# Pre-LayerNorm grouped-query attention with FP8-rounded feed-forward and residual

A Trainium2 kernel in Tile, and a series of changes to it. Each change is traced through the code, then its result is given.

The kernel handles 8 blocks of 512 tokens. Keys, values and queries are projected, keys and queries are rotated and stacked as high and low halves, and attention then runs 64 units of 256 queries for four heads, each in four rounds of four key chunks. Two double-bank PSUM tiles carry the scores on, each to every second chunk, by adding key differences, ScalarE takes the exponentials, GpSimd and accumulating DMAs fold probabilities into partial sums, and PE accumulates outputs and denominators. Row maxima of the next unit's scores are computed one unit ahead in three rotating banks, one of which `bank` can lend to background work. That work (projections, output products, second norm, weight rounding) sits in generator jobs that `fill` and `advance` step, while Tile's tracked dependencies and tag slots order every engine and DMA.

## The inputs

The reference program's inputs, by name, type and shape:

~~~text
L0_attn_x: float32 [2, 2048, 512]
L0_attn_wq: float32 [512, 512]
L0_attn_bq: float32 [512]
L0_attn_wk: float32 [512, 64]
L0_attn_bk: float32 [64]
L0_attn_wv: float32 [512, 64]
L0_attn_bv: float32 [64]
L0_attn_wo: float32 [512, 512]
L0_attn_bo: float32 [512]
L0_ffn_weight: bfloat16 [512, 512]
~~~

## The kernel

This version passes the check below.

~~~python
from contextlib import ExitStack
import concourse.bass as bass
import concourse.tile as tile
from concourse import bass_isa, mybir
from concourse._compat import with_exitstack
from concourse.masks import make_identity
F32 = mybir.dt.float32
F32R = mybir.dt.float32r
BF16 = mybir.dt.bfloat16
U32 = mybir.dt.uint32
AF = mybir.ActivationFunctionType
ALU = mybir.AluOpType
AX = mybir.AxisListType
P = 128
HEADS = 16
GROUPS = 2
HD = 32
TB = 512
NT = TB // P
EPS = 1e-5
E4M3_MAX = 448.0
@with_exitstack
def preln_attn_fp8_ffn_kernel(
    ctx: ExitStack,
    tc: tile.TileContext,
    x: bass.AP,
    wq: bass.AP,
    bq: bass.AP,
    wk: bass.AP,
    bk: bass.AP,
    wv: bass.AP,
    bv: bass.AP,
    wo: bass.AP,
    bo: bass.AP,
    w_ffn: bass.AP,
    cos_t: bass.AP,
    sin_t: bass.AP,
    rot_t: bass.AP,
    out: bass.AP,
):
    nc = tc.nc
    B, S, D = x.shape
    NB = S // TB
    NTS = S // P
    NKB = S // TB
    DC = D // P
    NBLK = B * NB
    QUADS = HEADS // 4
    KD = GROUPS * HD
    SCALE = 1.0 / HD
    HB = 256
    HT = HB // P
    HALVES = TB // HB
    ROUND = 4
    ROUNDS = NTS // ROUND
    LEAD = 4
    ON_PE, ON_DVE, OTHER = "PE", "DVE", "other"
    LATER = "later"
    BACK = HB
    const = ctx.enter_context(tc.tile_pool(name="const", bufs=1))
    xpool = ctx.enter_context(tc.tile_pool(name="x", bufs=3))
    keys = ctx.enter_context(tc.tile_pool(name="keys", bufs=1))
    wide = ctx.enter_context(tc.tile_pool(name="wide", bufs=1))
    ppool = ctx.enter_context(tc.tile_pool(name="p", bufs=4))
    papool = ctx.enter_context(tc.tile_pool(name="pa", bufs=5))
    w2 = ctx.enter_context(tc.tile_pool(name="w2", bufs=6))
    cs = ctx.enter_context(tc.tile_pool(name="cs", bufs=1))
    small = ctx.enter_context(tc.tile_pool(name="small", bufs=4))
    dram = ctx.enter_context(tc.tile_pool(name="dram", bufs=1, space=bass.MemoryType.DRAM))
    ps_t = ctx.enter_context(tc.tile_pool(name="ps_t", bufs=1, space=bass.MemoryType.PSUM))
    ps_s = ctx.enter_context(tc.tile_pool(name="ps_s", bufs=1, space=bass.MemoryType.PSUM))
    ps_av = ctx.enter_context(tc.tile_pool(name="ps_av", bufs=1, space=bass.MemoryType.PSUM))
    def t2(name, dtype=F32):
        return w2.tile([P, TB], dtype, tag="w2", name=name)
    spread = [0]
    S_BANKS = 3
    s_next = [0]
    lent = [S_BANKS - 1]
    def s_bank():
        if s_next[0] == lent[0]:
            s_next[0] = (s_next[0] + 1) % S_BANKS
        tag = f"s{s_next[0]}"
        s_next[0] = (s_next[0] + 1) % S_BANKS
        return tag
    def bank(name, dtype=F32):
        shape = [P, TB * 4 // mybir.dt.size(dtype)] if dtype != F32 else [P, TB]
        if attending[0]:
            if lent[0] is None:
                lent[0] = s_next[0]
            return ps_s.tile(shape, dtype, tag=f"s{lent[0]}", name=name)
        if name[:2] in ("pk", "pq"):
            pool, tag = (ps_av, "av") if name[1] == "k" else (ps_s, f"s{S_BANKS - 1}")
            return pool.tile(shape, dtype, tag=tag, name=name)
        spread[0] += 1
        return ps_t.tile(shape, dtype, tag="EO"[spread[0] % 2], name=name)
    def give_back():
        if attending[0]:
            lent[0] = None
    x_in = x.rearrange("b (n t p) d -> (b n) p t d", t=NT, p=P)
    y_out = out.rearrange("b (n t p) d -> (b n) p t d", t=NT, p=P)
    def load_x(n, name):
        t = xpool.tile([P, NT, D], F32, tag="x", name=f"x_{name}_{n}")
        nc.sync.dma_start(t, x_in[n])
        return t
    x_kv = {0: load_x(0, "kv")}
    wkv_sb = const.tile([P, DC, 2 * KD], F32, tag="wkv", name="wkv_sb")
    nc.scalar.dma_start(wkv_sb[:, :, :KD], wk.rearrange("(c p) n -> p c n", p=P))
    nc.scalar.dma_start(wkv_sb[:, :, KD:], wv.rearrange("(c p) n -> p c n", p=P))
    bkv_sb = const.tile([2 * KD, 1], F32, tag="bkv", name="bkv_sb")
    bq_sb = const.tile([P, DC], F32, tag="bq", name="bq_sb")
    with nc.allow_non_contiguous_dma(reason="biases onto partitions"):
        nc.scalar.dma_start(bkv_sb[:KD], bk.rearrange("(p o) -> p o", o=1))
        nc.scalar.dma_start(bkv_sb[KD:], bv.rearrange("(p o) -> p o", o=1))
    rot_sb = const.tile([P, P], F32, tag="rot", name="rot_sb")
    nc.scalar.dma_start(rot_sb, rot_t)
    attending = [False]
    def load_tables(n):
        blk = n % NB
        if attending[0]:
            csb = cs.tile([P, 2, TB], F32, tag="cs", name=f"cs_{n}")
        else:
            csb = papool.tile([P, 2, TB], F32, tag="pa", name=f"cs_{n}")
        nc.sync.dma_start(csb[:, 0, :], cos_t[:, blk * TB : (blk + 1) * TB])
        nc.sync.dma_start(csb[:, 1, :], sin_t[:, blk * TB : (blk + 1) * TB])
        return csb
    tables = {0: load_tables(0)}
    x_kv[1] = load_x(1, "kv")
    wq_sb = const.tile([P, DC, D], F32, tag="wq", name="wq_sb")
    nc.scalar.dma_start(wq_sb, wq.rearrange("(c p) n -> p c n", p=P))
    with nc.allow_non_contiguous_dma(reason="biases onto partitions"):
        nc.scalar.dma_start(bq_sb, bq.rearrange("(c p) -> p c", p=P))
    tables[1] = load_tables(1)
    x_kv[2] = load_x(2, "kv")
    wo_sb = const.tile([P, DC, D], F32, tag="wo", name="wo_sb")
    bo_sb = const.tile([P, D], F32, tag="bo", name="bo_sb")
    ident = const.tile([P, P], F32, tag="ident", name="ident")
    make_identity(nc, ident)
    ident_bf = const.tile([P, P], BF16, tag="ident_bf", name="ident_bf")
    nc.vector.tensor_copy(ident_bf, ident)
    neg_half = const.tile([P, NT], F32, tag="neg_half", name="neg_half")
    nc.gpsimd.memset(neg_half, -0.5)
    ones = const.tile([P, HD], F32, tag="ones", name="ones")
    nc.gpsimd.memset(ones, 1.0)
    sel = const.tile([P, 4, P], F32R, tag="sel", name="sel")
    nc.gpsimd.memset(sel.bitcast(F32), 0.0)
    for j in range(4):
        nc.gpsimd.memset(sel[j * HD : j * HD + 2, j, :].bitcast(F32), -1.0)
    mrow = const.tile([P, HB], F32R, tag="mrow", name="mrow")
    nc.gpsimd.memset(mrow.bitcast(F32), 0.0)
    def layernorm_stats(src, mean, rstd, name, tiles=range(NT)):
        stats = small.tile([P, NT, 6], F32, tag="stats", name=f"stats_{name}")
        mv = small.tile([P, NT, 2], F32, tag="mv", name=f"mv_{name}")
        for i in tiles:
            yield ON_DVE
            nc.vector.bn_stats(stats[:, i, :], src[:, i, :])
            nc.vector.bn_aggr(mv[:, i, :], stats[:, i, :])
        at = slice(tiles[0], tiles[-1] + 1)
        var = small.tile([P, NT], F32, tag="var", name=f"var_{name}")
        nc.vector.tensor_scalar(var[:, at], mv[:, at, 1], EPS, None, ALU.add)
        nc.vector.tensor_copy(mean[:, at], mv[:, at, 0])
        nc.gpsimd.tensor_tensor(rstd[:, at], var[:, at], neg_half[:, at], ALU.pow)
        if attending[0]:
            yield LATER
    def quantized_scale(amax, scale, inv, name):
        across = bank(f"across_{name}")
        nc.tensor.transpose(across[:1, :P], amax, ident)
        whole = small.tile([1, 1], F32, tag="whole", name=f"whole_{name}")
        nc.vector.tensor_reduce(whole, across[:1, :P], AX.X, ALU.max)
        give_back()
        down = bank(f"down_{name}")
        nc.tensor.matmul(down[:, :1], sel[:1, 0, :].bitcast(F32), whole, start=True, stop=True)
        nc.vector.tensor_scalar(scale, down[:, :1], -1.0 / E4M3_MAX, 1e-12, ALU.mult, ALU.max)
        give_back()
        nc.vector.reciprocal(inv, scale)
    def round_e4m3(dst, v, magic):
        nc.vector.tensor_scalar(
            magic.bitcast(U32), v.bitcast(U32), 0x7F800000, None, ALU.bitwise_and
        )
        nc.vector.tensor_scalar(magic, magic, 2.0**-6, 1.5 * 2.0**20, ALU.max, ALU.mult)
        yield ON_DVE
        nc.vector.tensor_tensor(v, v, magic, ALU.add)
        nc.vector.tensor_tensor(dst, v, magic, ALU.subtract)
    def halves(src, rows, name):
        hi = t2(f"hi_{name}", F32R)
        lo = t2(f"lo_{name}", F32R)
        nc.scalar.copy(hi[:rows], src)
        nc.gpsimd.tensor_tensor(lo[:rows], src, hi[:rows].bitcast(F32), ALU.subtract)
        return hi, lo
    mean1 = const.tile([P, NBLK, NT], F32, tag="mean1", name="mean1")
    rstd1 = const.tile([P, NBLK, NT], F32, tag="rstd1", name="rstd1")
    def normalized(n, xt, xnT, name):
        def normalize(i):
            if attending[0]:
                xn = t2(f"xn_{name}_{i}")
            else:
                xn = ppool.tile([P, 2, TB], F32, tag="p", name=f"xn_{name}_{i}")[:, 0, :]
            nc.vector.tensor_scalar(
                xn,
                xt[:, i, :],
                mean1[:, n, i : i + 1],
                rstd1[:, n, i : i + 1],
                ALU.subtract,
                ALU.mult,
            )
            return xn
        for i in range(0, NT, 2):
            xn = {}
            for h in (i, i + 1):
                yield ON_DVE
                xn[h] = normalize(h)
            for h in (i, i + 1):
                yield ON_PE
                tp = bank(f"tp_{name}_{h}")
                for c in range(DC):
                    nc.tensor.transpose(
                        tp[:, c * P : (c + 1) * P], xn[h][:, c * P : (c + 1) * P], ident
                    )
                nc.scalar.copy(
                    xnT[:, :, h * P : (h + 1) * P], tp.rearrange("p (c t) -> p c t", c=DC)
                )
                give_back()
    def product(dst, lhs, rhs, chunks=DC):
        for c in range(chunks):
            yield ON_PE
            nc.tensor.matmul(dst, lhs(c), rhs(c), start=(c == 0), stop=(c == chunks - 1))
    sign = const.tile([P, 1], F32, tag="sign", name="sign")
    nc.vector.tensor_reduce(sign, rot_sb, AX.X, ALU.add)
    nc.vector.tensor_scalar(sign, sign, -1.0, None, ALU.mult)
    def swapped(q, rows, name):
        t = t2(f"sw_{name}")
        half = HD // 2
        for at in range(0, rows, half):
            to = at ^ half
            nc.sync.dma_start(t[to : to + half, :], q[at : at + half, :])
        return t
    def rotate(t, csb, rows):
        nc.vector.scalar_tensor_tensor(
            t[:rows], t[:rows], sign[:rows], csb[:rows, 1, :], ALU.mult, ALU.mult
        )
    def rotated(q, csb, name):
        yield ON_PE
        r = bank(f"r_{name}")
        nc.tensor.matmul(r, rot_sb, q, start=True, stop=True)
        yield ON_DVE
        u = t2(f"u_{name}")
        nc.vector.tensor_tensor(u, r, csb[:, 1, :], ALU.mult)
        return u
    def rope(dst, q, u, rows, csb):
        nc.gpsimd.tensor_tensor(q[:rows], q[:rows], csb[:rows, 0, :], ALU.mult)
        nc.gpsimd.tensor_tensor(dst, u[:rows], q[:rows], ALU.add)
    stacked = {
        what: keys.tile([P, GROUPS, S], F32R, tag=what, name=what) for what in ("kS", "dkS")
    }
    halves_far = {
        (what, b): dram.tile([KD, 2, S], F32, tag=f"{what}_far_{b}", name=f"{what}_far_{b}")
        for what in ("kS", "dkS")
        for b in range(B)
    }
    vX = {}
    kx = const.tile([KD, BACK + TB], F32, tag="kx", name="kx")
    def stack(dst, src):
        for r, part in enumerate(src):
            nc.sync.dma_start(dst(slice(r * HD, (r + 1) * HD)).bitcast(F32), part)
    def fetch_keys(what, b, g):
        far = halves_far[what, b]
        stack(
            lambda rows: stacked[what][rows, g, :],
            [far[g * HD : (g + 1) * HD, h, :] for h in (0, 0, 1, 1)],
        )
    xnT_far = {
        n: dram.tile([P, DC, TB], F32, tag=f"xnT_far_{n}", name=f"xnT_far_{n}")
        for n in range(1, NBLK)
    }
    def load_xnT(n):
        t = xpool.tile([P, DC, TB], F32, tag="x", name=f"xnT_q_{n}")
        nc.sync.dma_start(t, xnT_far[n])
        return t
    def project_kv(n, xt, xnT, csb):
        b, blk = divmod(n, NB)
        yield from layernorm_stats(xt, mean1[:, n, :], rstd1[:, n, :], f"1_{n}")
        yield from normalized(n, xt, xnT, f"kv_{n}")
        if n > 0:
            nc.sync.dma_start(xnT_far[n], xnT)
        if b not in vX:
            vX[b] = wide.tile([P, NTS, GROUPS, HD], F32, tag="vX", name=f"vX_{b}", bufs=2)
        pk = bank(f"pk_{n}")
        yield from product(pk, lambda c: wkv_sb[:, c, :], lambda c: xnT[:, c, :])
        if blk == 0:
            nc.gpsimd.memset(kx[:, :BACK], 0.0)
        else:
            nc.gpsimd.tensor_copy(kx[:, :BACK], kx[:, TB:])
        kv = t2(f"kv_{n}")
        nc.scalar.activation(kv, pk, AF.Identity, bias=bkv_sb)
        give_back()
        if attending[0]:
            u = swapped(kv, KD, f"k_{n}")
        else:
            u = yield from rotated(kv, csb, f"k_{n}")
        yield ON_PE
        tv = bank(f"tv_{n}")
        for i in range(NT):
            nc.tensor.transpose(tv[:, i * P : (i + 1) * P], kv[:, i * P : (i + 1) * P], ident)
        nc.scalar.copy(
            vX[b][:, blk * NT : (blk + 1) * NT, :, :].rearrange("p i g d -> p i (g d)"),
            tv.rearrange("p (i k) -> p i k", i=NT)[:, :, KD:],
        )
        give_back()
        if attending[0]:
            beside.insert(0, Job(stack_keys(n, kv, u, csb), due=step[0] + 2))
        else:
            yield from stack_keys(n, kv, u, csb)
    def stack_keys(n, kv, u, csb):
        b, blk = divmod(n, NB)
        if attending[0]:
            yield ON_DVE
            rotate(u, csb, KD)
        rope(kx[:, BACK:], kv, u, KD, csb)
        cols = slice(blk * TB, (blk + 1) * TB)
        for what in ("kS", "dkS"):
            yield OTHER
            if what == "kS":
                src = kx[:, BACK:]
            else:
                src = t2(f"dk_{n}")[:KD]
                nc.gpsimd.tensor_tensor(src, kx[:, BACK:], kx[:, :TB], ALU.subtract)
            if attending[0]:
                yield LATER
                yield OTHER
            far = halves_far[what, b]
            for h, part in enumerate(halves(src, KD, f"{what}_{n}")):
                nc.sync.dma_start(far[:, h, cols], part[:KD].bitcast(F32))
            if b == 0:
                far = far.rearrange("(g d) h t -> d h g t", g=GROUPS)
                stack(
                    lambda rows: stacked[what][rows, :, cols],
                    [far[:, h, :, cols] for h in (0, 0, 1, 1)],
                )
        keys_done.add(n)
    keys_done = set()
    q_raw = {}
    def project_q(n, xnT, csb):
        q = wide.tile([P, QUADS, TB], F32, tag="q", name=f"q_{n}", bufs=2)
        for m in range(QUADS):
            pq = bank(f"pq_{n}_{m}")
            yield from product(
                pq, lambda c, m=m: wq_sb[:, c, m * P : (m + 1) * P], lambda c: xnT[:, c, :]
            )
            raw = q[:, m, :]
            nc.scalar.activation(raw, pq, AF.Identity, bias=bq_sb[:, m : m + 1])
            give_back()
            if attending[0]:
                u = swapped(raw, P, f"q_{n}_{m}")
                beside.insert(0, Job(turn(n, m, raw, u, csb), due=step[0] + 2))
            else:
                u = yield from rotated(raw, csb, f"q_{n}_{m}")
                rope(raw, raw, u, P, csb)
                q_raw[n, m] = raw
    def turn(n, m, raw, u, csb):
        yield ON_DVE
        rotate(u, csb, P)
        rope(raw, raw, u, P, csb)
        q_raw[n, m] = raw
    quads = [(n, quad) for n in range(NBLK) for quad in range(QUADS)]
    units = [(k, half) for k in range(len(quads)) for half in range(HALVES)]
    qst = {}
    def stack_queries(k):
        n, quad = quads[k]
        hi, lo = halves(q_raw.pop((n, quad)), P, f"q_{n}_{quad}")
        qst[k] = wide.tile([P, 4, TB], F32R, tag="qst", name=f"qst_{k}", bufs=2)
        far = dram.tile([P, 2, TB], F32, tag=f"q_far_{k % 2}", name=f"q_far_{k}")
        for h, part in enumerate((hi, lo)):
            nc.sync.dma_start(far[:, h, :], part.bitcast(F32))
        far = far.rearrange("(j d) h t -> d h j t", j=4)
        stack(lambda rows: qst[k][rows, :, :], [far[:, h, :, :] for h in (0, 1, 0, 1)])
    def batch(k):
        return quads[k][0] // NB
    def group(k):
        return quads[k][1] // (QUADS // GROUPS)
    split = []
    def split_maxima():
        if split:
            mview, mx = split.pop()
            nc.vector.tensor_tensor(
                mview[:, :, :, 1], mx, mview[:, :, :, 0].bitcast(F32), ALU.subtract
            )
    def scores_for_maxima():
        for u, (k, half) in enumerate(units):
            part = small.tile([P, HT, 4, NKB], F32, tag="part", name=f"part_{u}", bufs=3)
            order = [(i, kb) for i in range(HT) for kb in range(NKB)]
            for i, kb in order if u else sorted(order, key=lambda at: at[1]):
                for j in range(4):
                    s = ps_s.tile([P, TB], F32, tag=s_bank(), name=f"s_{u}_{i}_{kb}_{j}")
                    at = (half * HT + i) * P
                    nc.tensor.matmul(
                        s,
                        qst[k][:, j, at : at + P],
                        stacked["kS"][:, group(k), kb * TB : (kb + 1) * TB],
                        start=True,
                        stop=True,
                    )
                    nc.vector.tensor_reduce(part[:, i, j, kb : kb + 1], s, AX.X, ALU.max)
                    if j == 1:
                        split_maxima()
                        yield u
                if (i, kb) == (HT - 1, NKB - 1):
                    mview = mrow.rearrange("p (i j r) -> p i j r", i=HT, j=4)
                    mx = small.tile([P, HT, 4], F32, tag="mx", name=f"mx_{u}")
                    nc.vector.tensor_reduce(mx, part, AX.X, ALU.max)
                    nc.scalar.copy(mview[:, :, :, 0], mx)
                    split.append((mview, mx))
                yield u
    maxima = {}
    def gather_maxima(u):
        split_maxima()
        tp = ps_s.tile([P, TB], F32, tag=s_bank(), name=f"mtp_{u}")
        for i in range(HT):
            nc.tensor.transpose(
                tp[:, i * P : (i + 1) * P], mrow[:, i * P : (i + 1) * P].bitcast(F32), ident
            )
        mT = wide.tile([P, HB], F32R, tag="mT", name=f"mT_{u}")
        nc.scalar.copy(mT, tp[:, :HB])
        maxima[u] = mT
    mean2 = const.tile([P, NBLK, NT], F32, tag="mean2", name="mean2")
    rstd2 = const.tile([P, NBLK, NT], F32, tag="rstd2", name="rstd2")
    amax2 = const.tile([P, NBLK * NT], F32, tag="amax2", name="amax2")
    y_far = [
        dram.tile([P, NT, D], F32, tag=f"y_far_{n}", name=f"y_far_{n}") for n in range(NBLK - 2)
    ]
    y_near = {}
    def add_bias(xt, i):
        nc.gpsimd.tensor_tensor(xt[:, i, :], xt[:, i, :], bo_sb, ALU.add)
    def add_output(n, xt, attn, i, dims=range(DC)):
        po = bank(f"po_{n}_{i}_{dims[0]}")
        yield from product(
            po,
            lambda c: attn[:, dims[c], i * P : (i + 1) * P],
            lambda c: wo_sb[:, dims[c], :],
            len(dims),
        )
        yield ON_DVE
        nc.vector.tensor_tensor(xt[:, i, :], po, xt[:, i, :], ALU.add)
        give_back()
    def second_norm(n, xt, tiles=range(NT)):
        yield from layernorm_stats(
            xt, mean2[:, n, :], rstd2[:, n, :], f"2_{n}_{tiles[0]}", tiles
        )
        ends = small.tile([P, NT, 2], F32, tag="ends", name=f"ends_{n}_{tiles[0]}")
        for i in tiles:
            for e, op in enumerate((ALU.max, ALU.min)):
                yield ON_DVE
                nc.vector.tensor_reduce(ends[:, i, e : e + 1], xt[:, i, :], AX.X, op)
        at = slice(tiles[0], tiles[-1] + 1)
        yield ON_DVE
        for e in range(2):
            end = ends[:, at, e]
            nc.vector.tensor_tensor(end, end, mean2[:, n, at], ALU.subtract)
            nc.vector.tensor_tensor(end, end, rstd2[:, n, at], ALU.mult)
        nc.vector.tensor_reduce(
            amax2[:, n * NT + tiles[0] : n * NT + tiles[-1] + 1],
            ends[:, at, :],
            AX.X,
            ALU.max,
            apply_absolute_value=True,
        )
    def finish_block(n, attn):
        yield OTHER
        xt = x_res.pop(n)
        for i in range(NT):
            add_bias(xt, i)
            yield from add_output(n, xt, attn, i)
        if n < len(y_far):
            nc.sync.dma_start(y_far[n], xt)
        else:
            y_near[n] = xt
        beside.append(Job(ending(second_norm(n, xt), f"res_{n}")))
        if n == NBLK - 2:
            fetch_y(0, xpool, "x")
            fetch_y(1, wide, "xnT")
            fetch_y(2, wide, "q", bufs=2)
            fetch_y(3, wide, "attn", bufs=2)
    def finish_most(n, xt, attn):
        for i in range(NT):
            add_bias(xt, i)
            yield from add_output(n, xt, attn, i, range(DC - 1))
    def finish_rest(n, xt, attn, half):
        tiles = range(half * HT, (half + 1) * HT)
        for i in tiles:
            yield from add_output(n, xt, attn, i, range(DC - 1, DC))
        beside.append(Job(second_norm(n, xt, tiles)))
        y_near[n] = xt
    def fetch_y(n, pool, tag, **more):
        y_near[n] = pool.tile([P, NT, D], F32, tag=tag, name=f"y_{n}", **more)
        nc.sync.dma_start(y_near[n], y_far[n])
    w_scale = const.tile([P, 1], F32, tag="w_scale", name="w_scale")
    wT = const.tile([P, DC, D], BF16, tag="wT", name="wT")
    def prepare_weight(w_all):
        w = [w_all[:, o, :] for o in range(DC)]
        wmax = small.tile([P, DC], F32, tag="wmax", name="wmax")
        for o in range(DC):
            yield ON_DVE
            nc.vector.tensor_reduce(
                wmax[:, o : o + 1], w[o], AX.X, ALU.max, apply_absolute_value=True
            )
        wmax1 = small.tile([P, 1], F32, tag="wmax1", name="wmax1")
        nc.vector.tensor_reduce(wmax1, wmax, AX.X, ALU.max)
        yield LATER
        yield ON_PE
        inv = const.tile([P, 1], F32, tag="winv", name="winv")
        quantized_scale(wmax1, w_scale, inv, "w")
        for o in range(DC):
            yield ON_DVE
            v = t2(f"w_scaled_{o}")
            nc.vector.tensor_scalar(v, w[o], inv, None, ALU.mult)
            magic = t2(f"w_magic_{o}")
            yield from round_e4m3(w[o], v, magic)
            yield ON_PE
            tp = bank(f"wtp_{o}", BF16)[:, :D].rearrange("p (c t) -> p c t", c=DC)
            for c in range(DC):
                nc.tensor.transpose(tp[:, c, :], w[o][:, c * P : (c + 1) * P], ident_bf)
            nc.scalar.copy(wT[:, :, o * P : (o + 1) * P], tp)
            give_back()
    def run(steps):
        for _ in steps:
            pass
    def wide_block(tag, name, bufs=1):
        return wide.tile([P, DC, TB], F32, tag=tag, name=name, bufs=bufs)
    def together(*runs):
        live = list(runs)
        while live:
            for steps, n in list(live):
                for _ in range(n):
                    if next(steps, "end") == "end":
                        live.remove((steps, n))
                        break
    def first(steps, n):
        for _ in range(n):
            if next(steps, "end") == "end":
                return
            yield
    FRONT = 1 + 3 * NT
    MIDDLE = DC + 1
    QUERIES = DC + 2
    scores = scores_for_maxima()
    PART = HT * 2
    with tc.manual_schedule():
        xnT = {
            0: wide_block("xnT", "xnT_kv_0"),
            1: wide_block("attn", "xnT_kv_1", 2),
            2: wide_block("attn", "xnT_kv_2", 2),
        }
        kv = {n: project_kv(n, x_kv[n], xnT[n], tables[n]) for n in (0, 1)}
        q0 = project_q(0, xnT[0], tables[0])
        run(first(kv[0], FRONT))
        together((kv[0], 1), (first(kv[1], FRONT), 2))
        x_kv[3] = load_x(3, "kv")
        kv[2] = project_kv(2, x_kv[2], xnT[2], load_tables(2))
        queries = first(q0, 1 + QUERIES)
        together((kv[1], 1), (queries, 1), (first(kv[2], FRONT), 2))
        assert (0, 0) in q_raw
        stack_queries(0)
        nc.sync.dma_start(wo_sb, wo.rearrange("(c p) n -> p c n", p=P))
        nc.sync.dma_start(bo_sb, bo.partition_broadcast(P))
        queries = first(q0, QUERIES)
        together((kv[2], 1), (queries, 1))
        kv[3] = project_kv(3, x_kv[3], wide_block("q", "xnT_kv_3", 2), load_tables(3))
        together((first(kv[3], FRONT), 2), (first(scores, PART), 1))
        together((first(kv[3], MIDDLE), 1), (first(scores, PART), 1))
        together((kv[3], 1), (first(scores, PART), 1))
        run(first(scores, PART))
        gather_maxima(0)
    attending[0] = True
    class Job:
        def __init__(self, steps, kind=None, due=0):
            self.steps = steps
            self.due = due
            self.kind = kind
            if kind is None:
                self.step()
        def step(self):
            self.kind = next(self.steps, None)
            if self.kind == LATER:
                self.due = step[0] + 1
                self.kind = next(self.steps)
    step = [0]
    queue = [Job(q0, ON_PE)]
    beside = []
    finishing = []
    attn_of = {}
    def fill(kind, pieces=1):
        for _ in range(pieces):
            able = [
                (jobs, job)
                for jobs, some in ((finishing, 1), (queue, 1), (beside, len(beside)))
                for job in jobs[:some]
                if job.kind in (kind, OTHER) and job.due <= step[0]
            ]
            if able:
                jobs, job = able[0]
                job.step()
                if job.kind is None:
                    jobs.remove(job)
    x_res = {}
    x_taken, x_done, x_asked = [], set(), set()
    def advance():
        for jobs in (queue, beside):
            if jobs:
                jobs[0].step()
                if jobs[0].kind is None:
                    jobs.pop(0)
    def take_x(name):
        while len(x_taken) >= 3 and x_taken[-3] not in x_done:
            advance()
        x_taken.append(name)
    def ending(steps, name):
        yield from steps
        x_done.add(name)
    def later(project, n, x, *makes):
        yield OTHER
        made = [make() for make in makes]
        csb = load_tables(n)
        yield from project(n, x, *made, csb)
    def enqueue(u):
        k, half = units[u]
        n, quad = quads[k]
        if half == 0 and quad == 0:
            if NB + n < NBLK:
                m = NB + n
                take_x(f"kv_{m}")
                make = lambda m=m: wide_block("xnT", f"xnT_kv_{m}")
                steps = later(project_kv, m, load_x(m, "kv"), make)
                queue.append(Job(ending(steps, f"kv_{m}")))
            if n + 1 < NBLK:
                take_x(f"q_{n + 1}")
                steps = later(project_q, n + 1, load_xnT(n + 1))
                queue.append(Job(ending(steps, f"q_{n + 1}")))
            if n == NBLK - 2:
                take_x("w")
                w_all = xpool.tile([P, DC, D], BF16, tag="x", name="w_ffn")
                nc.sync.dma_start(w_all, w_ffn.rearrange("(c p) k -> p c k", p=P))
                queue.append(Job(ending(prepare_weight(w_all), "w")))
        soon = len(queue) <= 2 and u % (QUADS * HALVES) > 0 or n == NBLK - 1
        free = len(x_taken) < 3 or x_taken[-3] in x_done
        if n > 0 and n - 1 not in x_asked and soon and (free or len(queue) <= 1):
            x_asked.add(n - 1)
            take_x(f"res_{n - 1}")
            x_res[n - 1] = load_x(n - 1, "res")
            if n == NBLK - 1:
                take_x(f"res_{n}")
                x_res[n] = load_x(n, "res")
        if n == NBLK - 1 and quad == 3 and half == 0:
            for m, what in ((4, "kS"), (5, "dkS")):
                y_near[m] = stacked[what][:, 0, :].bitcast(F32).rearrange(
                    "p (i d) -> p i d", i=NT
                )
                nc.sync.dma_start(y_near[m], y_far[m])
        if half == 0:
            if k + 1 < len(quads) and k + 1 not in qst:
                while quads[k + 1] not in q_raw:
                    advance()
                stack_queries(k + 1)
            b = batch(k)
            if b + 1 < B and n == (b + 1) * NB - 1:
                if quad == 2:
                    while (b + 2) * NB - 1 not in keys_done:
                        advance()
                    fetch_keys("kS", b + 1, 0)
                    fetch_keys("dkS", b + 1, 0)
            if b > 0 and n == b * NB and quad == 0:
                fetch_keys("kS", b, 1)
                fetch_keys("dkS", b, 1)
    def finish_heads(u, avs):
        k, half = units[u]
        n, quad = quads[k]
        both = w2.tile([P, 2, HB], F32, tag="w2", name=f"both_{u}")
        nc.scalar.copy(both, avs)
        for c in range(HB // P):
            yield ON_DVE
            piece = both[:, 1, c * P : (c + 1) * P]
            nc.vector.reciprocal(piece, piece)
        nc.gpsimd.tensor_tensor(
            attn_of[n][:, quad, half * HB : (half + 1) * HB], both[:, 0, :], both[:, 1, :], ALU.mult
        )
        if n == NBLK - 1:
            if quad == QUADS - 2 and half == HALVES - 1:
                queue.append(Job(finish_most(n, x_res[n], attn_of[n])))
            elif quad == QUADS - 1:
                queue.append(Job(finish_rest(n, x_res[n], attn_of[n], half)))
        elif quad == QUADS - 1 and half == HALVES - 1:
            queue.append(Job(finish_block(n, attn_of.pop(n))))
    def columns(u, chunks, probs, sums, avs):
        k, half = units[u]
        for kc, p in zip(chunks, probs):
            for j in range(4):
                nc.tensor.matmul(
                    avs[j * HD : (j + 1) * HD, 0, :],
                    vX[batch(k)][:, kc, group(k), :],
                    p[:, j, :],
                    start=(kc == 0),
                    stop=(kc == NTS - 1),
                    tile_position=(0, j * HD),
                    skip_group_check=True,
                )
        for i, pa in enumerate(sums):
            for j in range(4):
                nc.tensor.matmul(
                    avs[j * HD : (j + 1) * HD, 1, :],
                    ones,
                    pa[:, j, :],
                    start=False,
                    stop=(chunks[-1] == NTS - 1 and i == len(sums) - 1),
                    tile_position=(0, j * HD),
                    skip_group_check=True,
                )
    def add_pair(u, kc, a, b):
        pa = papool.tile([P, 4, HB], F32, tag="pa", name=f"pa_{u}_{kc}")
        nc.gpsimd.tensor_tensor(pa, a, b, ALU.add)
        return pa
    def probabilities(u, T, kc):
        k, half = units[u]
        if kc < 2:
            for j in range(4):
                nc.tensor.matmul(
                    T[:, j, :],
                    sel[:, j, :],
                    maxima[u],
                    start=(j % 2 == 0),
                    stop=True,
                    skip_group_check=True,
                )
        for j in range(0, 4, 2):
            nc.tensor.matmul(
                T[:, j : j + 2, :],
                stacked["dkS"][:, group(k), kc * P : (kc + 1) * P],
                qst[k][:, j : j + 2, half * HB : (half + 1) * HB],
                start=False,
                stop=True,
                skip_group_check=True,
            )
        p = ppool.tile([P, 4, HB], F32, tag="p", name=f"p_{u}_{kc}")
        nc.scalar.activation(p, T, AF.Exp, scale=SCALE)
        return p
    with tc.manual_schedule():
        for _ in range(LEAD):
            next(scores)
        for u, (k, half) in enumerate(units):
            n, quad = quads[k]
            if half == 0 and quad == 0:
                attn_of[n] = wide.tile(
                    [P, QUADS, TB], F32, tag="attn", name=f"attn_{n}", bufs=2
                )
            enqueue(u)
            banks = [
                ps_t.tile([P, 4, HB], F32, tag="EO"[parity], name=f"T_{u}_{parity}")
                for parity in range(2)
            ]
            far_sums = []
            ending_soon = u >= len(units) - 2
            pieces = 2 if ending_soon else 1
            for r in range(ROUNDS):
                chunks = list(range(r * ROUND, (r + 1) * ROUND))
                step[0] += 1
                last = r == ROUNDS - 1
                next(scores, None)
                probs = [probabilities(u, banks[kc % 2], kc) for kc in chunks[:2]]
                pair = add_pair(u, chunks[0], *probs)
                next(scores, None)
                if last and u + 1 < len(units):
                    gather_maxima(u + 1)
                if r > 0:
                    fill(ON_PE, pieces)
                probs.append(probabilities(u, banks[0], chunks[2]))
                next(scores, None)
                probs.append(probabilities(u, banks[1], chunks[3]))
                if ending_soon:
                    fill(ON_DVE)
                if last:
                    sums = [pair, *probs[2:], *far_sums[1:]]
                else:
                    sums = []
                    far_sums.append(add_pair(u, chunks[2], *probs[2:]))
                    nc.gpsimd.dma_start(out=far_sums[r], in_=pair, accum_op=ALU.add)
                if r == 2:
                    nc.gpsimd.dma_start(out=far_sums[1], in_=far_sums[0], accum_op=ALU.add)
                fill(ON_PE, pieces)
                next(scores, None)
                fill(ON_DVE, 2)
                if r == 0:
                    avs = ps_av.tile([P, 2, HB], F32, tag="av", name=f"avs_{u}")
                columns(u, chunks, probs, sums, avs)
            finishing.append(Job(finish_heads(u, avs)))
        attending[0] = False
        for jobs in (finishing, queue, beside):
            while jobs:
                jobs[0].step()
                if jobs[0].kind is None:
                    jobs.pop(0)
    xmax = small.tile([P, 1], F32, tag="xmax", name="xmax")
    nc.vector.tensor_reduce(xmax, amax2, AX.X, ALU.max)
    x_scale = small.tile([P, 1], F32, tag="x_scale", name="x_scale")
    x_inv = small.tile([P, 1], F32, tag="x_inv", name="x_inv")
    quantized_scale(xmax, x_scale, x_inv, "x")
    times = const.tile([P, NBLK, NT], F32, tag="times", name="times")
    nc.vector.tensor_scalar(times, rstd2, x_inv, None, ALU.mult)
    plus = const.tile([P, NBLK, NT], F32, tag="plus", name="plus")
    nc.vector.scalar_tensor_tensor(plus, mean2, -1.0, times, ALU.mult, ALU.mult)
    y_scale = small.tile([P, 1], F32, tag="y_scale", name="y_scale")
    nc.vector.tensor_tensor(y_scale, x_scale, w_scale, ALU.mult)
    rounded = {}
    def round_half(n, half):
        v = ppool.tile([P, 2, D], F32, tag="p", name=f"v8_{n}_{half}")
        magic = wide.tile([P, 2, D], F32, tag="qst", name=f"magic_{n}_{half}", bufs=2)
        xq = papool.tile([P, 2, D], BF16, tag="pa", name=f"xq_{n}_{half}")
        for h in range(2):
            i = 2 * half + h
            nc.scalar.activation(
                v[:, h, :],
                y_near[n][:, i, :],
                AF.Identity,
                bias=plus[:, n, i : i + 1],
                scale=times[:, n, i : i + 1],
            )
        run(round_e4m3(xq, v, magic))
        rounded[n, half] = v, xq
    def transposed(n, i):
        xq = rounded[n, i // 2][1]
        tp = ps_s.tile([P, DC, P], BF16, tag=f"s{i % 2}", name=f"xtp_{n}_{i}")
        for c in range(DC):
            nc.tensor.transpose(tp[:, c, :], xq[:, i % 2, c * P : (c + 1) * P], ident_bf)
        xqT = w2.tile([P, DC, P], BF16, tag="w2", name=f"xqT_{n}_{i}")
        nc.scalar.copy(xqT, tp)
        return xqT
    def multiplied(n, i, xqT):
        v = rounded[n, i // 2][0]
        py = ps_t.tile([P, D], F32, tag="EO"[i % 2], name=f"py_{n}_{i}")
        for c in range(DC):
            nc.tensor.matmul(py, xqT[:, c, :], wT[:, c, :], start=(c == 0), stop=(c == DC - 1))
        y = w2.tile([P, D], BF16, tag="w2", name=f"y_{n}_{i}")
        nc.scalar.activation(y, py, AF.Copy, scale=y_scale)
        nc.vector.tensor_tensor(v[:, i % 2, :], y_near[n][:, i, :], y, ALU.add)
        if i % 2:
            nc.sync.dma_start(y_out[n][:, i - 1 : i + 1, :], v)
    with tc.manual_schedule():
        tiles = [(n, i) for n in range(NBLK) for i in range(NT)]
        AHEAD = 4
        for n, i in tiles[:AHEAD:2]:
            round_half(n, i // 2)
        ready = transposed(0, 0)
        for at, (n, i) in enumerate(tiles):
            if i % 2 == 0 and at + AHEAD < len(tiles):
                m, j = tiles[at + AHEAD]
                round_half(m, j // 2)
            ahead = transposed(*tiles[at + 1]) if at + 1 < len(tiles) else None
            multiplied(n, i, ready)
            ready = ahead
_INS = [
    "L0_attn_x",
    "L0_attn_wq",
    "L0_attn_bq",
    "L0_attn_wk",
    "L0_attn_bk",
    "L0_attn_wv",
    "L0_attn_bv",
    "L0_attn_wo",
    "L0_attn_bo",
    "L0_ffn_weight",
]
_OUTS = [((2, 2048, 512), "float32")]
def _tables(seq):
    import numpy as np
    exponent = np.arange(0, HD, 2, dtype=np.float32) / np.float32(HD)
    inv_freq = np.float32(1.0) / np.power(np.float64(2500), exponent).astype(np.float32)
    freqs = np.outer(inv_freq, np.arange(seq, dtype=np.float32)).astype(np.float32)
    freqs = np.tile(freqs, (P // (HD // 2), 1))
    rot = np.zeros((P, P), np.float32)
    for m in range(P):
        lower = m % HD < HD // 2
        rot[m + HD // 2 if lower else m - HD // 2, m] = -1.0 if lower else 1.0
    return {"cos": np.cos(freqs), "sin": np.sin(freqs), "rot": rot}
def kernel(**inputs):
    import numpy as _np
    import concourse.bacc as _bacc
    import concourse.tile as _tile
    from concourse import mybir as _mybir
    from concourse.bass_utils import run_bass_kernel_spmd as _run
    nc = _bacc.Bacc("TRN2", target_bir_lowering=False, num_devices=1)
    arrays, args = {}, []
    given = {name: inputs[name] for name in _INS}
    given.update(_tables(inputs["L0_attn_x"].shape[1]))
    for name, a in given.items():
        a = _np.ascontiguousarray(a)
        arrays[f"in_{name}_dram"] = a
        args.append(nc.dram_tensor(f"in_{name}_dram", a.shape, _mybir.dt.from_np(a.dtype), kind="ExternalInput").ap())
    for i, (shape, dtype) in enumerate(_OUTS):
        dt = _mybir.dt.from_np(_np.dtype(dtype))
        args.append(nc.dram_tensor(f"out_{i}_dram", shape, dt, kind="ExternalOutput").ap())
    with _tile.TileContext(nc) as tc:
        preln_attn_fp8_ffn_kernel(tc, *args)
    r = _run(nc, [arrays], core_ids=[0])
    return r.results[0]["out_0_dram"]
~~~

## The check

Each version is built for the chip and then run in the instruction-level simulator with its race detector on. The run must end, and the outputs must be finite and agree with the reference within bounds. A version can fail by a data race (a PSUM bank conflict among them), a semaphore race, a deadlock, NaN or inf, wrong values, a read of memory that it has not written, or a refusal by the build. The simulator fills memory that was never written with NaN and refuses most reads of bytes that still belong to an earlier tile. Tile gives a tile its slot at its first write; tiles of one tag take their slots in the order in which the code first writes them, while other ready work may be reordered; a deadlock over slots is found when the kernel is built.

## Change 1, to the kernel above

~~~diff
--- before.py
+++ after.py
@@ -62,7 +62,7 @@
     keys = ctx.enter_context(tc.tile_pool(name="keys", bufs=1))
     wide = ctx.enter_context(tc.tile_pool(name="wide", bufs=1))
     ppool = ctx.enter_context(tc.tile_pool(name="p", bufs=4))
-    papool = ctx.enter_context(tc.tile_pool(name="pa", bufs=5))
+    papool = ctx.enter_context(tc.tile_pool(name="pa", bufs=3))
     w2 = ctx.enter_context(tc.tile_pool(name="w2", bufs=6))
     cs = ctx.enter_context(tc.tile_pool(name="cs", bufs=1))
     small = ctx.enter_context(tc.tile_pool(name="small", bufs=4))
@@ -116,7 +116,7 @@
     attending = [False]
     def load_tables(n):
         blk = n % NB
-        if attending[0]:
+        if attending[0] or n == 0:
             csb = cs.tile([P, 2, TB], F32, tag="cs", name=f"cs_{n}")
         else:
             csb = papool.tile([P, 2, TB], F32, tag="pa", name=f"cs_{n}")
~~~

The change cuts the `pa` tag from five slots to three and places block 0's tables, `cs_0`, in the `cs` pool. Two things are to be checked: whether `far_sums[2]` can get a `pa` slot at `r == 2` without waiting on a DMA queued behind its own add, and whether the last read of `cs_0` can complete before a later table needs the single `cs` slot.

Every round makes a `pa` tile for `pair`, and rounds 0 to 2 make another for the far sum. The pairs of rounds 0 and 1 leave their slots once `nc.gpsimd.dma_start(out=far_sums[r], in_=pair, accum_op=ALU.add)` has read them. When unit 0's round 2 adds `far_sums[2]`, the three slots hold `far_sums[0]`, `far_sums[1]` and round 2's `pair`. `far_sums[0]` is last read by the DMA under `if r == 2`, behind that add on GpSimd. `far_sums[1]` is written by that same DMA and read in round 3. `pair` is read by the DMA that writes `far_sums[2]`. All three releases lie behind the add, and the add needs one of them. It still has to read chunks 10 and 11, so the four `p` slots keep chunks 10 to 13 and chunk 14 gets none.

`cs_0` is last read by `turn` for quads 2 and 3. The next `cs` tile comes from `load_tables(4)`, after `q0` has issued its swaps. That slot closes no circle; GpSimd has already stopped in unit 0.

Verdict: it deadlocks.

Result: the version deadlocked.

~~~text
DeadlockException: Deadlock detected!
Tile pa_0_10_913 (needed by I-914, InstTensorTensor from kernel.py::716) is waiting for a slot of tag 'pa' of pool 'pa' (bufs=3); all of that tag's slots are held by pa_0_2_775, pa_0_6_839, pa_0_8_879.
Tile p_0_14_975 (needed by I-976, InstActivation from kernel.py::740) is waiting for a slot of tag 'p' of pool 'p' (bufs=4); all of that tag's slots are held by p_0_10_901, p_0_11_911, p_0_12_953, p_0_13_957.
If the tiles on a line above must be live at the same time, raise bufs= for their tag or give some of them another tag.
  line 896, in kernel: with _tile.TileContext(nc) as tc:
~~~

## Change 2, to the kernel above

~~~diff
--- before.py
+++ after.py
@@ -132,7 +132,6 @@
     tables[1] = load_tables(1)
     x_kv[2] = load_x(2, "kv")
     wo_sb = const.tile([P, DC, D], F32, tag="wo", name="wo_sb")
-    bo_sb = const.tile([P, D], F32, tag="bo", name="bo_sb")
     ident = const.tile([P, P], F32, tag="ident", name="ident")
     make_identity(nc, ident)
     ident_bf = const.tile([P, P], BF16, tag="ident_bf", name="ident_bf")
@@ -427,8 +426,9 @@
         dram.tile([P, NT, D], F32, tag=f"y_far_{n}", name=f"y_far_{n}") for n in range(NBLK - 2)
     ]
     y_near = {}
-    def add_bias(xt, i):
-        nc.gpsimd.tensor_tensor(xt[:, i, :], xt[:, i, :], bo_sb, ALU.add)
+    def add_bias(xt):
+        rows = bo.partition_broadcast(P).unsqueeze(1).broadcast_to([P, NT, D])
+        nc.gpsimd.dma_start(out=xt, in_=rows, accum_op=ALU.add)
     def add_output(n, xt, attn, i, dims=range(DC)):
         po = bank(f"po_{n}_{i}_{dims[0]}")
         yield from product(
@@ -465,8 +465,9 @@
     def finish_block(n, attn):
         yield OTHER
         xt = x_res.pop(n)
+        add_bias(xt)
+        yield LATER
         for i in range(NT):
-            add_bias(xt, i)
             yield from add_output(n, xt, attn, i)
         if n < len(y_far):
             nc.sync.dma_start(y_far[n], xt)
@@ -479,8 +480,9 @@
             fetch_y(2, wide, "q", bufs=2)
             fetch_y(3, wide, "attn", bufs=2)
     def finish_most(n, xt, attn):
+        add_bias(xt)
+        yield LATER
         for i in range(NT):
-            add_bias(xt, i)
             yield from add_output(n, xt, attn, i, range(DC - 1))
     def finish_rest(n, xt, attn, half):
         tiles = range(half * HT, (half + 1) * HT)
@@ -559,7 +561,6 @@
         assert (0, 0) in q_raw
         stack_queries(0)
         nc.sync.dma_start(wo_sb, wo.rearrange("(c p) n -> p c n", p=P))
-        nc.sync.dma_start(bo_sb, bo.partition_broadcast(P))
         queries = first(q0, QUERIES)
         together((kv[2], 1), (queries, 1))
         kv[3] = project_kv(3, x_kv[3], wide_block("q", "xnT_kv_3", 2), load_tables(3))
@@ -582,6 +583,7 @@
                 self.due = step[0] + 1
                 self.kind = next(self.steps)
     step = [0]
+    NEVER = 10**9
     queue = [Job(q0, ON_PE)]
     beside = []
     finishing = []
~~~

The change drops `bo_sb` and adds the bias by one accumulating DMA from `bo` into the whole of `xt`, followed by a `LATER` yield. Two things are to be checked: whether that DMA adds `bo` once to every row, after the load of `xt` and before `add_output` reads it, and whether the bank taken for `po` across the `LATER` wait stays reserved through `lent`.

`load_x` fills `xt` from SP. `add_bias` names each of its [128, 4, 512] elements once as destination; only the source `rows` repeats. The Trainium skill's page "DMA: Bandwidth & Descriptors" gives accumulation to GpSimd's queue and requires a wait against other accesses of the same bytes. The load before and `nc.vector.tensor_tensor(xt[:, i, :], po, xt[:, i, :], ALU.add)` after touch the same tile, so Tile inserts those waits. `finish_block` calls `add_bias` once for blocks 0 to 6, `finish_most` once for block 7, and `finish_rest` never: each row gets `bo` once.

On `LATER`, `Job.step` sets `self.due = step[0] + 1` and calls `next` again, so `bank` sets `lent[0]` before the wait. `fill` sees only the first job of `queue`; no `beside` job calls `bank`, and a `finishing` job does so only when it constructs the jobs of `finish_most` and `finish_rest`. `finish_most` takes its bank when appended in unit 62; block 7 queues only `finish_block(6)` before it, 16 PE steps against seven `fill(ON_PE)` calls a unit. `finish_rest` is appended in unit 63 at the earliest, when no scores are left. `s_bank` skips `lent[0]` until `give_back()`, so scores keep the other two banks.

Verdict: it passes the check.

Result: the version passed the check.

## Change 3, to the kernel above

~~~diff
--- before.py
+++ after.py
@@ -203,10 +203,13 @@
                 ALU.mult,
             )
             return xn
+        if attending[0]:
+            neg_mean = small.tile([P, NT], F32, tag="neg_mean", name=f"neg_mean_{name}")
+            nc.scalar.mul(neg_mean, mean1[:, n, :], -1.0)
         for i in range(0, NT, 2):
             xn = {}
             for h in (i, i + 1):
-                yield ON_DVE
+                yield OTHER if attending[0] else ON_DVE
                 xn[h] = normalize(h)
             for h in (i, i + 1):
                 yield ON_PE
@@ -380,7 +383,7 @@
     def split_maxima():
         if split:
             mview, mx = split.pop()
-            nc.vector.tensor_tensor(
+            nc.gpsimd.tensor_tensor(
                 mview[:, :, :, 1], mx, mview[:, :, :, 0].bitcast(F32), ALU.subtract
             )
     def scores_for_maxima():
~~~

The change moves the subtraction in `split_maxima` to GpSimd, computes `neg_mean` during attention, and yields `OTHER` there before each normalization. Two things are to be checked: whether the low parts in `mrow` are written before the transposes in `gather_maxima` read them, and whether the six `w2` slots suffice for the order in which `fill` now issues the `xn` tiles.

A unit's scores are 16 yields, four of them taken ahead by `LEAD`. Unit `u + 1`'s sixteenth falls on the last `next(scores, None)` of unit `u`'s round 2, where ScalarE copies the high parts and `split` gets its pair. The first `next` of round 3 reaches `j == 1` of the following unit and calls `split_maxima`; GpSimd reads `mx` and the high parts, all in SBUF, and writes index 1. `gather_maxima(u + 1)` comes after the second `next` and itself begins with `split_maxima()`, which covers the last unit. Its transposes read `mrow`, so PE waits for both writers.

`normalized` issues two `xn` tiles, then the two `ON_PE` steps that transpose them, whichever `fill` steps it, so at most two `xn` are unread. Beside them stand one `both` and the swapped tiles of two waiting `turn` jobs: five of six slots. Once the head is on `ON_PE`, `fill(ON_DVE, 2)` issues those `turn` jobs within the unit, before `stack_queries` takes `hi` and `lo` at the next unit's start. `neg_mean` has its own tag and no reader.

Verdict: it passes the check.

Result: the version passed the check.

## Change 4, on top of change 2

~~~diff
--- before.py
+++ after.py
@@ -62,7 +62,7 @@
     keys = ctx.enter_context(tc.tile_pool(name="keys", bufs=1))
     wide = ctx.enter_context(tc.tile_pool(name="wide", bufs=1))
     ppool = ctx.enter_context(tc.tile_pool(name="p", bufs=4))
-    papool = ctx.enter_context(tc.tile_pool(name="pa", bufs=5))
+    papool = ctx.enter_context(tc.tile_pool(name="pa", bufs=3))
     w2 = ctx.enter_context(tc.tile_pool(name="w2", bufs=6))
     cs = ctx.enter_context(tc.tile_pool(name="cs", bufs=1))
     small = ctx.enter_context(tc.tile_pool(name="small", bufs=4))
@@ -593,7 +593,7 @@
             able = [
                 (jobs, job)
                 for jobs, some in ((finishing, 1), (queue, 1), (beside, len(beside)))
-                for job in jobs[:some]
+                for job in [job for job in jobs if job.due < NEVER][:some]
                 if job.kind in (kind, OTHER) and job.due <= step[0]
             ]
             if able:
@@ -601,14 +601,15 @@
                 job.step()
                 if job.kind is None:
                     jobs.remove(job)
+    without_x = {}
     x_res = {}
     x_taken, x_done, x_asked = [], set(), set()
     def advance():
         for jobs in (queue, beside):
-            if jobs:
-                jobs[0].step()
-                if jobs[0].kind is None:
-                    jobs.pop(0)
+            for job in [job for job in jobs if job.due < NEVER][:1]:
+                job.step()
+                if job.kind is None:
+                    jobs.remove(job)
     def take_x(name):
         while len(x_taken) >= 3 and x_taken[-3] not in x_done:
             advance()
@@ -646,6 +647,8 @@
             x_asked.add(n - 1)
             take_x(f"res_{n - 1}")
             x_res[n - 1] = load_x(n - 1, "res")
+            if n - 1 in without_x:
+                without_x.pop(n - 1).due = 0
             if n == NBLK - 1:
                 take_x(f"res_{n}")
                 x_res[n] = load_x(n, "res")
@@ -670,11 +673,10 @@
             if b > 0 and n == b * NB and quad == 0:
                 fetch_keys("kS", b, 1)
                 fetch_keys("dkS", b, 1)
-    def finish_heads(u, avs):
+    def finish_heads(u, both, sums):
         k, half = units[u]
         n, quad = quads[k]
-        both = w2.tile([P, 2, HB], F32, tag="w2", name=f"both_{u}")
-        nc.scalar.copy(both, avs)
+        nc.scalar.copy(both[:, 1, :], sums)
         for c in range(HB // P):
             yield ON_DVE
             piece = both[:, 1, c * P : (c + 1) * P]
@@ -688,13 +690,17 @@
             elif quad == QUADS - 1:
                 queue.append(Job(finish_rest(n, x_res[n], attn_of[n], half)))
         elif quad == QUADS - 1 and half == HALVES - 1:
-            queue.append(Job(finish_block(n, attn_of.pop(n))))
-    def columns(u, chunks, probs, sums, avs):
+            job = Job(finish_block(n, attn_of.pop(n)))
+            if n not in x_res:
+                job.due = NEVER
+                without_x[n] = job
+            queue.append(job)
+    def columns(u, chunks, probs, av):
         k, half = units[u]
         for kc, p in zip(chunks, probs):
             for j in range(4):
                 nc.tensor.matmul(
-                    avs[j * HD : (j + 1) * HD, 0, :],
+                    av[j * HD : (j + 1) * HD, :],
                     vX[batch(k)][:, kc, group(k), :],
                     p[:, j, :],
                     start=(kc == 0),
@@ -702,19 +708,27 @@
                     tile_position=(0, j * HD),
                     skip_group_check=True,
                 )
-        for i, pa in enumerate(sums):
+    def sum_up(dst, parts, start, stop):
+        for i, part in enumerate(parts):
             for j in range(4):
                 nc.tensor.matmul(
-                    avs[j * HD : (j + 1) * HD, 1, :],
+                    dst[j * HD : (j + 1) * HD, :],
                     ones,
-                    pa[:, j, :],
-                    start=False,
-                    stop=(chunks[-1] == NTS - 1 and i == len(sums) - 1),
+                    part[:, j, :],
+                    start=start and i == 0,
+                    stop=stop and i == len(parts) - 1,
                     tile_position=(0, j * HD),
                     skip_group_check=True,
                 )
     def add_pair(u, kc, a, b):
-        pa = papool.tile([P, 4, HB], F32, tag="pa", name=f"pa_{u}_{kc}")
+        far = kc % ROUND == 2
+        pa = papool.tile(
+            [P, 4, HB],
+            F32,
+            tag="pa" if far else "pair",
+            name=f"pa_{u}_{kc}",
+            bufs=3 if far else 2,
+        )
         nc.gpsimd.tensor_tensor(pa, a, b, ALU.add)
         return pa
     def probabilities(u, T, kc):
@@ -756,6 +770,7 @@
                 for parity in range(2)
             ]
             far_sums = []
+            whole = u == len(units) - 1
             ending_soon = u >= len(units) - 2
             pieces = 2 if ending_soon else 1
             for r in range(ROUNDS):
@@ -775,10 +790,7 @@
                 probs.append(probabilities(u, banks[1], chunks[3]))
                 if ending_soon:
                     fill(ON_DVE)
-                if last:
-                    sums = [pair, *probs[2:], *far_sums[1:]]
-                else:
-                    sums = []
+                if not (last and whole):
                     far_sums.append(add_pair(u, chunks[2], *probs[2:]))
                     nc.gpsimd.dma_start(out=far_sums[r], in_=pair, accum_op=ALU.add)
                 if r == 2:
@@ -788,8 +800,18 @@
                 fill(ON_DVE, 2)
                 if r == 0:
                     avs = ps_av.tile([P, 2, HB], F32, tag="av", name=f"avs_{u}")
-                columns(u, chunks, probs, sums, avs)
-            finishing.append(Job(finish_heads(u, avs)))
+                columns(u, chunks, probs, avs[:, 0, :])
+                if u > 0 and r == 0:
+                    sum_up(avs[:, 1, :], far_before[1:3], False, False)
+                elif u > 0 and r == 1:
+                    sum_up(avs[:, 1, :], far_before[3:], False, True)
+                    finishing.append(Job(finish_heads(u - 1, both, avs[:, 1, :])))
+            both = w2.tile([P, 2, HB], F32, tag="both", name=f"both_{u}", bufs=1)
+            nc.scalar.copy(both[:, 0, :], avs[:, 0, :])
+            far_before = far_sums
+        sums = ps_s.tile([P, TB], F32, tag=s_bank(), name="sums_last")[:, :HB]
+        sum_up(sums, [pair, *probs[2:], *far_sums[1:]], True, True)
+        finishing.append(Job(finish_heads(u, both, sums)))
         attending[0] = False
         for jobs in (finishing, queue, beside):
             while jobs:
~~~

The change splits the pair sums into tags `pa` and `pair`, defers each unit's denominator matmuls into the next unit, and parks jobs that lack `x_res`. Two things are to be checked: whether `cs_0` leaves its `pa` slot before unit 0's `far_sums` need all three, and whether the `far_before` tiles can be released by `sum_up` when the next unit's first far sum needs a slot.

`cs_0` is a `pa` tile, since `load_tables(0)` runs with `attending[0]` false. `q0` enters attention at quad 2's first `yield ON_PE`, with eight product steps left; unit 0 has 1 + 2 + 2 + 2 = 7 `fill(ON_PE)` calls. Quad 2's fourth step falls in round 2, where `step[0]` is 3, so its `turn` is due at 5, in unit 1; quad 3's is later. Both read `cs_0` in `rotate` and `rope`. Two slots remain, and rounds 0 and 1 put `far_sums[0]` and `far_sums[1]` there.

Round 2's add of `far_sums[2]` waits on GpSimd. `far_sums[0]` is freed by the DMA under `if r == 2`, behind that add; `far_sums[1]` by unit 1's `sum_up`; `cs_0` by `rope`, behind the add too. The circle closes. The add must still read chunks 10 and 11, so the four `p` slots keep 10 to 13 and chunk 14 gets none.

Unit 1's first far sum waits for `sum_up` of `far_before[1:3]` on PE, which does not read the new sum. That place is sound, but unit 0 stops first.

Verdict: it deadlocks.

Result: the version deadlocked.

~~~text
DeadlockException: Deadlock detected!
Tile pa_0_10_911 (needed by I-912, InstTensorTensor from kernel.py::732) is waiting for a slot of tag 'pa' of pool 'pa' (bufs=3); all of that tag's slots are held by cs_0_104, pa_0_2_773, pa_0_6_837.
Tile p_0_14_973 (needed by I-974, InstActivation from kernel.py::756) is waiting for a slot of tag 'p' of pool 'p' (bufs=4); all of that tag's slots are held by p_0_10_899, p_0_11_909, p_0_12_951, p_0_13_955.
If the tiles on a line above must be live at the same time, raise bufs= for their tag or give some of them another tag.
  line 920, in kernel: with _tile.TileContext(nc) as tc:
~~~

## Change 5, on top of change 2

~~~diff
--- before.py
+++ after.py
@@ -62,7 +62,7 @@
     keys = ctx.enter_context(tc.tile_pool(name="keys", bufs=1))
     wide = ctx.enter_context(tc.tile_pool(name="wide", bufs=1))
     ppool = ctx.enter_context(tc.tile_pool(name="p", bufs=4))
-    papool = ctx.enter_context(tc.tile_pool(name="pa", bufs=5))
+    papool = ctx.enter_context(tc.tile_pool(name="pa", bufs=3))
     w2 = ctx.enter_context(tc.tile_pool(name="w2", bufs=6))
     cs = ctx.enter_context(tc.tile_pool(name="cs", bufs=1))
     small = ctx.enter_context(tc.tile_pool(name="small", bufs=4))
@@ -116,7 +116,7 @@
     attending = [False]
     def load_tables(n):
         blk = n % NB
-        if attending[0]:
+        if attending[0] or n == 0:
             csb = cs.tile([P, 2, TB], F32, tag="cs", name=f"cs_{n}")
         else:
             csb = papool.tile([P, 2, TB], F32, tag="pa", name=f"cs_{n}")
@@ -593,7 +593,7 @@
             able = [
                 (jobs, job)
                 for jobs, some in ((finishing, 1), (queue, 1), (beside, len(beside)))
-                for job in jobs[:some]
+                for job in [job for job in jobs if job.due < NEVER][:some]
                 if job.kind in (kind, OTHER) and job.due <= step[0]
             ]
             if able:
@@ -601,14 +601,15 @@
                 job.step()
                 if job.kind is None:
                     jobs.remove(job)
+    without_x = {}
     x_res = {}
     x_taken, x_done, x_asked = [], set(), set()
     def advance():
         for jobs in (queue, beside):
-            if jobs:
-                jobs[0].step()
-                if jobs[0].kind is None:
-                    jobs.pop(0)
+            for job in [job for job in jobs if job.due < NEVER][:1]:
+                job.step()
+                if job.kind is None:
+                    jobs.remove(job)
     def take_x(name):
         while len(x_taken) >= 3 and x_taken[-3] not in x_done:
             advance()
@@ -646,6 +647,8 @@
             x_asked.add(n - 1)
             take_x(f"res_{n - 1}")
             x_res[n - 1] = load_x(n - 1, "res")
+            if n - 1 in without_x:
+                without_x.pop(n - 1).due = 0
             if n == NBLK - 1:
                 take_x(f"res_{n}")
                 x_res[n] = load_x(n, "res")
@@ -670,11 +673,10 @@
             if b > 0 and n == b * NB and quad == 0:
                 fetch_keys("kS", b, 1)
                 fetch_keys("dkS", b, 1)
-    def finish_heads(u, avs):
+    def finish_heads(u, both, sums):
         k, half = units[u]
         n, quad = quads[k]
-        both = w2.tile([P, 2, HB], F32, tag="w2", name=f"both_{u}")
-        nc.scalar.copy(both, avs)
+        nc.scalar.copy(both[:, 1, :], sums)
         for c in range(HB // P):
             yield ON_DVE
             piece = both[:, 1, c * P : (c + 1) * P]
@@ -688,13 +690,17 @@
             elif quad == QUADS - 1:
                 queue.append(Job(finish_rest(n, x_res[n], attn_of[n], half)))
         elif quad == QUADS - 1 and half == HALVES - 1:
-            queue.append(Job(finish_block(n, attn_of.pop(n))))
-    def columns(u, chunks, probs, sums, avs):
+            job = Job(finish_block(n, attn_of.pop(n)))
+            if n not in x_res:
+                job.due = NEVER
+                without_x[n] = job
+            queue.append(job)
+    def columns(u, chunks, probs, av):
         k, half = units[u]
         for kc, p in zip(chunks, probs):
             for j in range(4):
                 nc.tensor.matmul(
-                    avs[j * HD : (j + 1) * HD, 0, :],
+                    av[j * HD : (j + 1) * HD, :],
                     vX[batch(k)][:, kc, group(k), :],
                     p[:, j, :],
                     start=(kc == 0),
@@ -702,19 +708,27 @@
                     tile_position=(0, j * HD),
                     skip_group_check=True,
                 )
-        for i, pa in enumerate(sums):
+    def sum_up(dst, parts, start, stop):
+        for i, part in enumerate(parts):
             for j in range(4):
                 nc.tensor.matmul(
-                    avs[j * HD : (j + 1) * HD, 1, :],
+                    dst[j * HD : (j + 1) * HD, :],
                     ones,
-                    pa[:, j, :],
-                    start=False,
-                    stop=(chunks[-1] == NTS - 1 and i == len(sums) - 1),
+                    part[:, j, :],
+                    start=start and i == 0,
+                    stop=stop and i == len(parts) - 1,
                     tile_position=(0, j * HD),
                     skip_group_check=True,
                 )
     def add_pair(u, kc, a, b):
-        pa = papool.tile([P, 4, HB], F32, tag="pa", name=f"pa_{u}_{kc}")
+        far = kc % ROUND == 2
+        pa = papool.tile(
+            [P, 4, HB],
+            F32,
+            tag="pa" if far else "pair",
+            name=f"pa_{u}_{kc}",
+            bufs=3 if far else 2,
+        )
         nc.gpsimd.tensor_tensor(pa, a, b, ALU.add)
         return pa
     def probabilities(u, T, kc):
@@ -756,6 +770,7 @@
                 for parity in range(2)
             ]
             far_sums = []
+            whole = u == len(units) - 1
             ending_soon = u >= len(units) - 2
             pieces = 2 if ending_soon else 1
             for r in range(ROUNDS):
@@ -775,10 +790,7 @@
                 probs.append(probabilities(u, banks[1], chunks[3]))
                 if ending_soon:
                     fill(ON_DVE)
-                if last:
-                    sums = [pair, *probs[2:], *far_sums[1:]]
-                else:
-                    sums = []
+                if not (last and whole):
                     far_sums.append(add_pair(u, chunks[2], *probs[2:]))
                     nc.gpsimd.dma_start(out=far_sums[r], in_=pair, accum_op=ALU.add)
                 if r == 2:
@@ -788,8 +800,18 @@
                 fill(ON_DVE, 2)
                 if r == 0:
                     avs = ps_av.tile([P, 2, HB], F32, tag="av", name=f"avs_{u}")
-                columns(u, chunks, probs, sums, avs)
-            finishing.append(Job(finish_heads(u, avs)))
+                columns(u, chunks, probs, avs[:, 0, :])
+                if u > 0 and r == 0:
+                    sum_up(avs[:, 1, :], far_before[1:3], False, False)
+                elif u > 0 and r == 1:
+                    sum_up(avs[:, 1, :], far_before[3:], False, True)
+                    finishing.append(Job(finish_heads(u - 1, both, avs[:, 1, :])))
+            both = w2.tile([P, 2, HB], F32, tag="both", name=f"both_{u}", bufs=1)
+            nc.scalar.copy(both[:, 0, :], avs[:, 0, :])
+            far_before = far_sums
+        sums = ps_s.tile([P, TB], F32, tag=s_bank(), name="sums_last")[:, :HB]
+        sum_up(sums, [pair, *probs[2:], *far_sums[1:]], True, True)
+        finishing.append(Job(finish_heads(u, both, sums)))
         attending[0] = False
         for jobs in (finishing, queue, beside):
             while jobs:
~~~

The change moves `cs_0` to the `cs` pool, splits the pair sums into two tags, defers denominators to the next unit, and parks jobs lacking `x_res`. Two things are to be checked: whether three `pa` slots hold `far_before` and the new `far_sums` without a circular wait, and whether the last read of `cs_0` can complete before a later table needs the `cs` slot.

The `pa` tag starts attention with `cs_1`, `cs_2` and `cs_3`, all read by the finished `kv` runs. Unit 0's rounds 0 to 2 take the three slots for far sums; the DMA of `far_sums[0]` into `far_sums[1]` at `r == 2` frees one, and round 3 takes it. Unit 1's round 0 then finds `far_before[1]`, `[2]` and `[3]` in place, and its add waits. PE goes on: `columns` needs `p` chunks 0 to 3, whose slots come free through unit 0's adds, and `sum_up` reads `far_before[1:3]`. Two slots free up for rounds 0 and 1, round 1's `sum_up` frees the third for round 2, and the DMA at `r == 2` frees one for round 3. No release waits on the add.

`cs_0` is last read by `turn` for quads 2 and 3, in `rotate` on VectorE and `rope` on GpSimd. `load_tables(4)` runs only after `q0` leaves the queue, so the swap DMAs that both `turn` jobs need precede it on SP. Its DMA waits there, while the two reads need nothing queued behind it.

Verdict: it passes the check.

Result: the version passed the check.

## Change 6, on top of change 5

~~~diff
--- before.py
+++ after.py
@@ -94,7 +94,8 @@
         spread[0] += 1
         return ps_t.tile(shape, dtype, tag="EO"[spread[0] % 2], name=name)
     def give_back():
-        if attending[0]:
+        if attending[0] and lent[0] is not None:
+            s_next[0] = (lent[0] + 1) % S_BANKS
             lent[0] = None
     x_in = x.rearrange("b (n t p) d -> (b n) p t d", t=NT, p=P)
     y_out = out.rearrange("b (n t p) d -> (b n) p t d", t=NT, p=P)
@@ -155,8 +156,9 @@
             nc.vector.bn_aggr(mv[:, i, :], stats[:, i, :])
         at = slice(tiles[0], tiles[-1] + 1)
         var = small.tile([P, NT], F32, tag="var", name=f"var_{name}")
-        nc.vector.tensor_scalar(var[:, at], mv[:, at, 1], EPS, None, ALU.add)
-        nc.vector.tensor_copy(mean[:, at], mv[:, at, 0])
+        engine = nc.gpsimd if attending[0] else nc.vector
+        engine.tensor_scalar(var[:, at], mv[:, at, 1], EPS, None, ALU.add)
+        engine.tensor_copy(mean[:, at], mv[:, at, 0])
         nc.gpsimd.tensor_tensor(rstd[:, at], var[:, at], neg_half[:, at], ALU.pow)
         if attending[0]:
             yield LATER
@@ -191,6 +193,11 @@
         def normalize(i):
             if attending[0]:
                 xn = t2(f"xn_{name}_{i}")
+                nc.scalar.activation(
+                    xn, xt[:, i, :], AF.Identity, bias=neg_mean[:, i : i + 1]
+                )
+                nc.scalar.activation(xn, xn, AF.Copy, scale=rstd1[:, n, i : i + 1])
+                return xn
             else:
                 xn = ppool.tile([P, 2, TB], F32, tag="p", name=f"xn_{name}_{i}")[:, 0, :]
             nc.vector.tensor_scalar(
@@ -202,10 +209,13 @@
                 ALU.mult,
             )
             return xn
+        if attending[0]:
+            neg_mean = small.tile([P, NT], F32, tag="neg_mean", name=f"neg_mean_{name}")
+            nc.scalar.mul(neg_mean, mean1[:, n, :], -1.0)
         for i in range(0, NT, 2):
             xn = {}
             for h in (i, i + 1):
-                yield ON_DVE
+                yield OTHER if attending[0] else ON_DVE
                 xn[h] = normalize(h)
             for h in (i, i + 1):
                 yield ON_PE
@@ -379,7 +389,7 @@
     def split_maxima():
         if split:
             mview, mx = split.pop()
-            nc.vector.tensor_tensor(
+            nc.gpsimd.tensor_tensor(
                 mview[:, :, :, 1], mx, mview[:, :, :, 0].bitcast(F32), ALU.subtract
             )
     def scores_for_maxima():
@@ -399,7 +409,6 @@
                     )
                     nc.vector.tensor_reduce(part[:, i, j, kb : kb + 1], s, AX.X, ALU.max)
                     if j == 1:
-                        split_maxima()
                         yield u
                 if (i, kb) == (HT - 1, NKB - 1):
                     mview = mrow.rearrange("p (i j r) -> p i j r", i=HT, j=4)
@@ -453,8 +462,10 @@
         yield ON_DVE
         for e in range(2):
             end = ends[:, at, e]
-            nc.vector.tensor_tensor(end, end, mean2[:, n, at], ALU.subtract)
-            nc.vector.tensor_tensor(end, end, rstd2[:, n, at], ALU.mult)
+            nc.gpsimd.tensor_tensor(end, end, mean2[:, n, at], ALU.subtract)
+            nc.gpsimd.tensor_tensor(end, end, rstd2[:, n, at], ALU.mult)
+        yield LATER
+        yield ON_DVE
         nc.vector.tensor_reduce(
             amax2[:, n * NT + tiles[0] : n * NT + tiles[-1] + 1],
             ends[:, at, :],
@@ -779,15 +790,16 @@
                 last = r == ROUNDS - 1
                 next(scores, None)
                 probs = [probabilities(u, banks[kc % 2], kc) for kc in chunks[:2]]
+                split_maxima()
                 pair = add_pair(u, chunks[0], *probs)
                 next(scores, None)
-                if last and u + 1 < len(units):
-                    gather_maxima(u + 1)
                 if r > 0:
                     fill(ON_PE, pieces)
                 probs.append(probabilities(u, banks[0], chunks[2]))
                 next(scores, None)
                 probs.append(probabilities(u, banks[1], chunks[3]))
+                if last and u + 1 < len(units):
+                    gather_maxima(u + 1)
                 if ending_soon:
                     fill(ON_DVE)
                 if not (last and whole):
~~~

The change moves small normalization and maxima steps to GpSimd and ScalarE, issues `split_maxima` and `gather_maxima` at other points, and makes `give_back` set `s_next`. Two things are to be checked: whether `mrow` holds both parts of unit `u + 1` when `gather_maxima` transposes it, and whether the bank `s_bank` hands out after `give_back` can be released without waiting on later PE work.

A unit's scores are 16 yields, four taken ahead by `LEAD`. Unit `u + 1`'s sixteenth is the last `next(scores, None)` of unit `u`'s round 2: ScalarE writes the high parts and `split` gets one pair. In round 3 the loop's `split_maxima()` follows the first `next`, and GpSimd writes the low parts. `gather_maxima(u + 1)` follows the third `next`, count 19, and its transposes wait for both writers of `mrow`. The next unit's copy into `mrow` comes at count 32, so both parts still belong to `u + 1`.

`give_back` sets `s_next` one past the returned bank. A score tile's `nc.vector.tensor_reduce` is issued right after its matmul, the `mtp` tile's `nc.scalar.copy(mT, tp[:, :HB])` right after its transposes, and a lent bank's evacuation before `give_back()`. Whichever bank `s_bank` returns, the last reader of its former tile is already issued on VectorE or ScalarE and depends on earlier PE work. While scores are left, only a lent tile stays open across yields, and `s_bank` skips it. The new order can make PE wait for a reduction but never for itself.

Verdict: it passes the check.

Result: the version passed the check.
